# A change to a kernel

A Trainium2 kernel in raw Bass. Each change is traced through the code before it is run; then its result is given, and at the end why.

## The inputs

From the reference program:

~~~python
kernel_name = 'mk_macaron_d1_jaxref_r4_4f53df'
_drawn_inputs = setup_inputs
def setup_inputs(seed: int=0):
    np.random.seed(seed)
    _w = jnp.asarray
    def _L0_attn_setup():
        import jax, jax.numpy as jnp
        import numpy as np
        B, S, D, H, R = (8, 256, 256, 8, 32)
        DH = D // H
        def _lowrank(xh, U, V, b):
            t = jnp.einsum('bshd,hrd->bshr', xh, V)
            return jnp.einsum('bshr,hdr->bshd', t, U) + b
        key = jax.random.key(seed)
        ks = jax.random.split(key, 10)
        p = lambda k, shape: jax.random.normal(k, shape, dtype=jnp.float32) * 0.02
        return {'x': jax.random.normal(ks[0], (B, S, D), dtype=jnp.float32), 'Uq': p(ks[1], (H, DH, R)), 'Vq': p(ks[2], (H, R, DH)), 'bq': p(ks[3], (H, DH)), 'Uk': p(ks[4], (H, DH, R)), 'Vk': p(ks[5], (H, R, DH)), 'bk': p(ks[6], (H, DH)), 'Uv': p(ks[7], (H, DH, R)), 'Vv': p(ks[8], (H, R, DH)), 'bv': p(ks[9], (H, DH))}
    _L0_attn_in = _L0_attn_setup()
    def _L0_ffn_setup():
        import math
        import jax, jax.numpy as jnp
        import numpy as np
        B, T, D = (4, 1024, 256)
        H = 16
        HD = D // H
        CAP = int(1024 * 0.125)
        DFF = int(D * 4 * 2 / 3)
        EPS = 1e-06
        def rmsnorm(x, g):
            return x * jax.lax.rsqrt(jnp.mean(x * x, axis=-1, keepdims=True) + EPS) * g
        key = jax.random.key(seed)
        ks = jax.random.split(key, 9)
        s = lambda k, shape: jax.random.normal(k, shape, jnp.float32) * 0.02
        return {'x': jax.random.normal(ks[0], (B, T, D), jnp.float32), 'w_router': s(ks[1], (D,)), 'W_qkv': s(ks[2], (3 * D, D)), 'W_out': s(ks[3], (D, D)), 'g1': jnp.ones((D,), jnp.float32), 'g2': jnp.ones((D,), jnp.float32), 'W1': s(ks[4], (DFF, D)), 'W2': s(ks[5], (DFF, D)), 'W3': s(ks[6], (D, DFF))}
    _L0_ffn_in = _L0_ffn_setup()
    _d = {'L0_attn_x': _L0_attn_in['x'], 'L0_attn_Uq': _L0_attn_in['Uq'], 'L0_attn_Vq': _L0_attn_in['Vq'], 'L0_attn_bq': _L0_attn_in['bq'], 'L0_attn_Uk': _L0_attn_in['Uk'], 'L0_attn_Vk': _L0_attn_in['Vk'], 'L0_attn_bk': _L0_attn_in['bk'], 'L0_attn_Uv': _L0_attn_in['Uv'], 'L0_attn_Vv': _L0_attn_in['Vv'], 'L0_attn_bv': _L0_attn_in['bv'], 'L0_ffn_w_router': _L0_ffn_in['w_router'], 'L0_ffn_W_qkv': _L0_ffn_in['W_qkv'], 'L0_ffn_W_out': _L0_ffn_in['W_out'], 'L0_ffn_g1': _L0_ffn_in['g1'], 'L0_ffn_g2': _L0_ffn_in['g2'], 'L0_ffn_W1': _L0_ffn_in['W1'], 'L0_ffn_W2': _L0_ffn_in['W2'], 'L0_ffn_W3': _L0_ffn_in['W3']}
    _x0 = _d['L0_attn_x']
    _d['L0_attn_x'] = jax.random.normal(jax.random.fold_in(jax.random.key(seed), 1), (8, 2048, 256), dtype=_x0.dtype)
    del _x0
    return _d
def setup_inputs(seed=0):
    import zlib
    import numpy as np
    out = dict(_drawn_inputs(seed))
    spreads = {'L0_ffn_g1': (1.0, 0.6), 'L0_ffn_g2': (1.0, 0.6)}
    factors = {'L0_attn_Uq': 8.0,
     'L0_attn_Vq': 8.0,
     'L0_attn_bq': 8.0,
     'L0_attn_Uk': 8.0,
     'L0_attn_Vk': 8.0,
     'L0_attn_Uv': 8.0,
     'L0_attn_Vv': 8.0,
     'L0_attn_bv': 4.111,
     'L0_ffn_w_router': 8.0,
     'L0_ffn_W_qkv': 8.0,
     'L0_ffn_W_out': 8.0,
     'L0_ffn_W1': 8.0,
     'L0_ffn_W2': 8.0,
     'L0_ffn_W3': 8.0}
    for name, (base, spread) in spreads.items():
        noise = np.random.default_rng([zlib.crc32(name.encode()), seed]).standard_normal(out[name].shape)
        drawn = base * np.exp(spread * noise) if base else spread * noise
        out[name] = jnp.asarray(drawn.astype(out[name].dtype))
    for name, factor in factors.items():
        out[name] = (out[name] * factor).astype(out[name].dtype)
    return out
~~~

## The kernel

This version passes the check below. Parts that the changes do not touch are left out, as marked.

~~~python
from contextlib import ExitStack, contextmanager
import concourse.bass as bass
from concourse import mybir
P = 128
F32 = mybir.dt.float32
F32R = mybir.dt.float32r
U32 = mybir.dt.uint32
I32 = mybir.dt.int32
ALU = mybir.AluOpType
ACT = mybir.ActivationFunctionType
AX = mybir.AxisListType
B, S, D = 8, 2048, 256
T = S // P
H, DH = 8, 32
HG = P // DH
NG = H // HG
# ... lines 17 to 24 left out
class Chain:
    def __init__(self, engine, semaphore, base=0):
        self.engine, self.semaphore, self.base, self.n = engine, semaphore, base, 0
    def step(self, instruction):
        self.n += 1
        instruction.then_inc(self.semaphore, 1)
        self.engine.wait_ge(self.semaphore, self.base + self.n)
        return instruction
@contextmanager
def cleared_semaphores(nc):
    used = []
    yield used
    nc.clear_and_free_semaphores(used)
    nc.all_engine_barrier()
def score_pass(nc, tag, x, add, w_router, y, scores):
    adding = add is not None
# ... lines 41 to 44 left out
    HALF = TG // 2
    OWN = 14
    with ExitStack() as ctx:
        used = ctx.enter_context(cleared_semaphores(nc))
        def sb(name, shape, dt=F32):
            return ctx.enter_context(nc.sbuf_tensor(f"{tag}_{name}", shape, dt))
        def sem(name):
            handle = nc.alloc_semaphore(f"{tag}_{name}")
            used.append(handle)
            return handle
        xb = sb("x", [P, NBUF, TG, D])
        ab = sb("add", [P, NBUF, TG, D]) if adding else None
# ... lines 57 to 66 left out
        pt = ctx.enter_context(nc.psum_tensor(f"{tag}_pt", [P, P], F32))
        pw = ctx.enter_context(nc.psum_tensor(f"{tag}_pw", [P, 512], F32))
# ... lines 69 to 86 left out
        block = ctx.enter_context(nc.Block())
        @block.sync
        def _(sp):
            def load(b, half):
                k = b % NBUF
                rows = slice(b * ROWS + half * HALF * P, b * ROWS + (half + 1) * HALF * P)
                tiles = slice(half * HALF, (half + 1) * HALF)
                sp.dma_start(xb[:, k, tiles], x[rows, :].rearrange("(t p) d -> p t d", p=P)).then_inc(x_in[2 * k + half], 16)
                if adding:
                    sp.dma_start(ab[:, k, tiles], add[rows, :].rearrange("(t p) d -> p t d", p=P)
                                 ).then_inc(a_in[2 * k + half], 16)
            load(0, 0)
            sp.dma_start(w[:], w_router.partition_broadcast(P)).then_inc(w_in, 16)
            load(0, 1)
            for b in range(1, GROUPS):
                if b >= NBUF:
                    sp.wait_ge(products_done, (b - NBUF + 1) * TG)
                    sp.wait_ge(y_half_done, (b - NBUF + 1) * 2)
                load(b, 0)
                load(b, 1)
        @block.gpsimd
        def _(pool):
            nc.gpsimd.memset(ones[:], 1.0).then_inc(id_ready, 1)
            pool.wait_ge(id_ready, 1)
            nc.gpsimd.affine_select(out=ident[:], in_=ones[:], compare_op=ALU.is_equal, fill=0.0, base=0,
                                    pattern=[[-1, P]], channel_multiplier=1).then_inc(id_ready, 1)
            if adding:
                for b in range(GROUPS):
                    k = b % NBUF
                    for q in range(TG // 4):
                        half = q // (HALF // 4)
                        pool.wait_ge(x_in[2 * k + half], b // NBUF * 16 + 16)
                        pool.wait_ge(a_in[2 * k + half], b // NBUF * 16 + 16)
                        t4 = slice(4 * q, 4 * q + 4)
                        nc.gpsimd.tensor_tensor(xb[:, k, t4], xb[:, k, t4], ab[:, k, t4], ALU.add).then_inc(added, 1)
        @block.vector
        def _(dve):
# ... lines 124 to 126 left out
            def affine_step(b, n):
# ... lines 128 to 134 left out
                elif n == 1:
                    nc.vector.tensor_tensor(v[1], me, mo, ALU.subtract).then_inc(dve_own, 1)
# ... lines 137 to 177 left out
                elif n == 16:
                    dve.wait_ge(dve_own, own + 14)
                    nc.vector.tensor_tensor(sall[:, b, :], v[2], v[3], ALU.subtract).then_inc(scores_done, 1)
# ... lines 181 to 199 left out
        @block.scalar
        def _(act):
            act.wait_ge(w_in, 16)
            nc.scalar.copy(pw[:, 0:D], w[:]).then_inc(w_copied, 1)
            for b in range(GROUPS):
                k = b % NBUF
                act.wait_ge(var_ready, b + 1)
                nc.scalar.activation(sm[:, k, 6, :], sm[:, k, 5, :], ACT.Sqrt).then_inc(std_ready, 1)
                act.wait_ge(affine_ready, b + 1)
                if b >= NBUF:
                    act.wait_ge(y_out[k], b // NBUF * 32)
                for half in range(2):
                    for t in range(half * HALF, half * HALF + HALF):
                        last = nc.scalar.activation(yb[:, k, t, :], xb[:, k, t, :], ACT.Identity,
                                                    scale=sm[:, k, 0, t:t + 1], bias=sm[:, k, 1, t:t + 1])
                    last.then_inc(y_half_done, 1)
                    act.wait_ge(y_half_done, 2 * b + half + 1)
                    rows = slice(b * ROWS + half * HALF * P, b * ROWS + (half + 1) * HALF * P)
                    act.dma_start(y[rows, :].rearrange("(t p) d -> p t d", p=P),
                                  yb[:, k, half * HALF:half * HALF + HALF]).then_inc(y_out[k], 16)
            act.wait_ge(transposed, 1)
            nc.scalar.copy(sT[:], pt[:]).then_inc(sT_done, 1)
            act.wait_ge(sT_done, 1)
            act.dma_start(scores, sT[:]).then_inc(s_out, 16)
            act.wait_ge(s_out, 16)
            for k in range(NBUF):
                act.wait_ge(y_out[k], 32 * len(range(k, GROUPS, NBUF)))
        @block.tensor
        def _(pe):
            pe.wait_ge(id_ready, 2)
            pe.wait_ge(scores_done, GROUPS)
            nc.tensor.transpose(pt[:], sall[:].rearrange("p b t -> p (b t)"), ident[:]).then_inc(transposed, 1)
class FfnWeights:
    COUNT = 8 * 16
    def __init__(self, nc, tag, ctx, w_qkvT, w_outT, g1, g2, w1T, w2T, w3T):
        NC = D // P
        def sb(name, shape):
            return ctx.enter_context(nc.sbuf_tensor(f"{tag}_{name}", shape, F32))
        self.sources = (w_qkvT, w_outT, w1T, w2T, w3T, g1, g2)
        self.tiles = (sb("wqkv", [P, NC, 3 * D]), sb("wout", [P, NC, D]), sb("w1", [P, NC, DFF]),
                      sb("w2", [P, NC, DFF]), sb("w3", [P, DFF_TILES, D]), sb("gain", [P, 2, NC]))
        used = ctx.enter_context(cleared_semaphores(nc))
        self.loaded = nc.alloc_semaphore(f"{tag}_loaded")
        used.append(self.loaded)
    def load(self, queue):
        w_qkvT, w_outT, w1T, w2T, w3T, g1, g2 = self.sources
        wqkv, wout, w1, w2, w3, gain = self.tiles
        full = DFF // P
        queue.dma_start(wqkv[:], w_qkvT.rearrange("(c p) n -> p c n", p=P)).then_inc(self.loaded, 16)
        queue.dma_start(wout[:], w_outT.rearrange("(c p) n -> p c n", p=P)).then_inc(self.loaded, 16)
        queue.dma_start(w1[:], w1T.rearrange("(c p) n -> p c n", p=P)).then_inc(self.loaded, 16)
        queue.dma_start(w2[:], w2T.rearrange("(c p) n -> p c n", p=P)).then_inc(self.loaded, 16)
        queue.dma_start(w3[:, 0:full, :], w3T[0:full * P, :].rearrange("(c p) n -> p c n", p=P)
                        ).then_inc(self.loaded, 16)
# ... lines 254 to 259 stand in the diff
    L = S // QUARTERS
    with ExitStack() as ctx:
        used = ctx.enter_context(cleared_semaphores(nc))
        def sb(name, shape, dt=F32):
            return ctx.enter_context(nc.sbuf_tensor(f"{tag}_{name}", shape, dt))
        def sem(name):
            handle = nc.alloc_semaphore(f"{tag}_{name}")
            used.append(handle)
            return handle
# ... lines 269 to 283 left out
        before = sb("before", [P, 2, Q])
# ... lines 285 to 287 left out
        pt = ctx.enter_context(nc.psum_tensor(f"{tag}_pt", [P, 2, Q], F32))
        prow = ctx.enter_context(nc.psum_tensor(f"{tag}_prow", [P, B], F32))
        loaded = sem("loaded")
# ... lines 291 to 296 left out
        zeroed = sem("zeroed")
# ... lines 298 to 303 left out
        block = ctx.enter_context(nc.Block())
        @block.sync
        def _(sp):
            sp.dma_start(sc[:], scores.rearrange("(q t) p -> q (t p)", q=Q)).then_inc(loaded, 16)
            weights.load(sp)
            sp.wait_ge(tops_done, 1)
            sp.dma_start(top_dram.rearrange("(q c) -> q c", q=Q), top[:]).then_inc(top_out, 16)
            sp.wait_ge(top_out, 16)
            sp.dma_start(all_top[:].rearrange("p q c -> p (q c)"), top_dram.partition_broadcast(P)
                         ).then_inc(all_top_in, 16)
        @block.gpsimd
        def _(pool):
            nc.gpsimd.memset(ones[:], 1.0).then_inc(consts, 1)
            nc.gpsimd.iota(ints[:, 0:Q], pattern=[[L, Q]], base=0, channel_multiplier=0).then_inc(consts, 1)
            nc.gpsimd.iota(ints[:, Q:2 * Q], pattern=[[0, Q]], base=0, channel_multiplier=1).then_inc(consts, 1)
            nc.gpsimd.iota(ints[:, 2 * Q:2 * Q + CAP], pattern=[[1, CAP]], base=0, channel_multiplier=0
                           ).then_inc(consts, 1)
            pool.wait_ge(consts, 4)
            nc.gpsimd.affine_select(out=ident[:], in_=ones[:], compare_op=ALU.is_equal, fill=0.0, base=0,
                                    pattern=[[-1, Q]], channel_multiplier=1).then_inc(consts, 1)
            nc.gpsimd.tensor_copy(floats[:], ints[:]).then_inc(consts, 1)
        CONSTS = 6
        @block.vector
        def _(dve):
            nc.vector.memset(before[:], 0.0).then_inc(zeroed, 1)
            own = Chain(dve, own_done)
            dve.wait_ge(loaded, 16)
# ... lines 331 to 344 left out
            dve.wait_ge(zeroed, 1)
# ... lines 346 to 368 left out
            nc.vector.tensor_copy(picked, prow[:]).then_inc(picked_done, 1)
            dve.wait_ge(picked_done, 1)
        @block.tensor
        def _(pe):
            pe.wait_ge(consts, CONSTS)
            pe.wait_ge(tops_done, 1)
            pe.wait_ge(indices_done, 1)
            nc.tensor.transpose(pt[:, 0, :], top[:], ident[:])
            nc.tensor.transpose(pt[:, 1, :], indexf[:], ident[:]).then_inc(transposed, 1)
            pe.wait_ge(rows_done, 1)
            for b in range(B):
                pe.wait_ge(is_rank_done, b + 1)
                for j in range(QUARTERS):
                    q = b * QUARTERS + j
# ... lines 383 to 389 stand in the diff
    NC = D // P
    GH = P // FD
    ATT_SCALE = float(FD) ** -0.5
    DVE_HEADS = 6
    with ExitStack() as ctx:
        used = ctx.enter_context(cleared_semaphores(nc))
        def sb(name, shape, dt=F32):
            return ctx.enter_context(nc.sbuf_tensor(f"{tag}_{name}", shape, dt))
        def sem(name):
            handle = nc.alloc_semaphore(f"{tag}_{name}")
            used.append(handle)
            return handle
        wqkv, wout, w1, w2, w3, gain = weights.tiles
        weights_in = weights.loaded
        WEIGHTS = weights.COUNT
# ... lines 405 to 434 left out
        ps = ctx.enter_context(nc.psum_tensor(f"{tag}_ps", [P, 8, 512], F32))
# ... lines 436 to 493 left out
        block = ctx.enter_context(nc.Block())
        @block.gpsimd
        def _(pool):
            for i in range(ROUNDS):
                for b in range(i * NB, i * NB + NB):
                    rows = bass.IndirectOffsetOnAxis(ap=picked[:, b:b + 1], axis=0)
# ... lines 500 to 522 left out
            for i in range(ROUNDS):
# ... lines 524 to 529 left out
                        rowsum[:, s, DVE_HEADS:FH].unsqueeze(2).to_broadcast([P, FH - DVE_HEADS, P]),
                        ALU.mult).then_inc(pool_probs_done, 1)
                for s in range(NB):
                    pool.wait_ge(row_done, at(s))
                    nc.gpsimd.indirect_dma_start(
# ... lines 535 to 542 stand in the diff
                                             AX.X, ALU.add))
            dve.wait_ge(weights_in, WEIGHTS)
            def c(i, n):
                return sm[:, i, n, :]
            def newton(i, r, var, scratch, out, done):
# ... lines 548 to 552 left out
            for i in range(ROUNDS):
# ... lines 554 to 563 left out
                own.step(nc.vector.tensor_tensor(c(i, 1), me, mo, ALU.subtract))
# ... lines 565 to 650 left out
        @block.scalar
        def _(act):
            act.wait_ge(weights_in, WEIGHTS)
            def norms(i):
# ... lines 655 to 659 left out
                for s in range(NB):
                    nc.scalar.activation(xh[:, i * NB + s, :], xs[:, i * NB + s, :], ACT.Identity, scale=sm[:, i, 7, s:s + 1],
                                         bias=sm[:, i, 10, s:s + 1]).then_inc(xh_done, 1)
# ... lines 663 to 667 left out
            for i in range(ROUNDS):
# ... lines 669 to 682 left out
                for s in range(NB):
                    act.wait_ge(max_done, at(s))
                    for h in range(FH):
                        last = nc.scalar.activation(att[:, s, h], att[:, s, h], ACT.Exp, scale=ATT_SCALE,
                                                    bias=rowmax[:, s, h:h + 1], accum_out=rowsum[:, s, h:h + 1])
# ... lines 688 to 712 left out
        @block.tensor
        def _(pe):
            pe.wait_ge(weights_in, WEIGHTS)
            pe.wait_ge(consts, 6)
            for i in range(ROUNDS):
# ... lines 718 to 787 left out
                def up(f):
# ... lines 789 to 791 left out
                    for which, w in enumerate((w1, w2)):
# ... lines 793 to 804 left out
                            last.then_inc(down_done, 1)
                up(0)
                up(1)
                for f in range(DFF_TILES):
# ... lines 809 to 815 stand in the diff
            return ctx.enter_context(nc.sbuf_tensor(f"{tag}_{name}", shape, dt))
        def sem(name):
            handle = nc.alloc_semaphore(f"{tag}_{name}")
            used.append(handle)
# ... lines 820 to 845 stand in the diff
        stats_done = sem("stats_done")
        dve_own = sem("dve_own")
        var_ready = sem("var_ready")
        std_ready = sem("std_ready")
        affine_ready = sem("affine_ready")
        xh_done = sem("xh_done")
        turned = sem("turned")
        xT_copied = sem("xT_copied")
        qk_done = sem("qk_done")
        v_done = sem("v_done")
# ... lines 856 to 865 stand in the diff
        def _(pool):
            nc.gpsimd.memset(ones[:], 1.0).then_inc(consts, 1)
            pool.wait_ge(consts, 1)
            nc.gpsimd.affine_select(out=ident[:], in_=ones[:], compare_op=ALU.is_equal, fill=0.0, base=0,
# ... lines 870 to 884 stand in the diff
            def store(i, k, n):
                at = (i * 2 + k) * NQ + n + 1
# ... lines 887 to 898 stand in the diff
                for k in range(2):
                    for n in range(NQ):
                        store(i, k, n)
                    load(i + 1, k)
            for k in range(2):
# ... lines 904 to 914 stand in the diff
            def statistics(k, loads, tiles):
                dve.wait_ge(x_in[k], loads * 16)
                for t in tiles:
                    nc.vector.bn_stats(stats[:, k, t, :], xb[:, k, t, :]).then_inc(stats_done, 1)
            def variances(b, k, first_batch=False):
# ... lines 920 to 926 left out
                own.step(nc.vector.tensor_tensor(c[1], me, mo, ALU.subtract))
# ... lines 928 to 944 left out
            scales(0, 0)
            def pair(i, last_pair=False):
                for k in range(2):
                    b = i * 2 + k
# ... lines 949 to 968 stand in the diff
                        if k == 0 or not last_pair:
                            if n < 2:
                                statistics(1 - k, i + 1 + k, range(n * T // 2, (n + 1) * T // 2))
                            if n == 1:
                                variances(b + 1, 1 - k)
                            if n == 2:
                                scales(b + 1, 1 - k)
            with dve.Fori(0, B // 2 - 1) as i:
                pair(i)
# ... lines 978 to 984 stand in the diff
            def normal(b, k, n):
                if n == 0:
                    act.wait_ge(affine_ready, b + 1)
                for t in range(n * TQ, (n + 1) * TQ):
                    nc.scalar.activation(xb[:, k, t, :], xb[:, k, t, :], ACT.Identity,
                                         scale=sm[:, k, 6, t:t + 1], bias=sm[:, k, 7, t:t + 1]).then_inc(xh_done, 1)
            roots(0, 0)
            normal(0, 0, 0)
            def pair(i, last_pair=False):
                for k in range(2):
                    b = i * 2 + k
                    for n in range(NQ):
                        at = b * NQ + n
                        act.wait_ge(turned, at + 1)
                        for g in range(NG):
                            nc.scalar.copy(xT[:, n % 2, g, :], pT[:, g, :]).then_inc(xT_copied, 1)
                        if n + 1 < NQ:
# ... lines 1002 to 1011 stand in the diff
            with act.Fori(0, B // 2 - 1) as i:
                pair(i)
            pair(B // 2 - 1, last_pair=True)
# ... lines 1015 to 1021 stand in the diff
                    last = nc.tensor.matmul(pT[:, at // 512, at % 512:at % 512 + P], facV[:, n, g, :],
                                            facU[:, n, g, :], start=True, stop=True)
            last.then_inc(w_done, 1)
            pe.wait_ge(w_copied, 2)
            def turn(b, k, n):
                for t in range(TQ):
                    if t == 0 or n == 0:
                        pe.wait_ge(xh_done, b * T + n * TQ + TQ)
                    for g in range(NG):
                        last = nc.tensor.transpose(pT[:, g, t * P:(t + 1) * P],
                                                   xb[:, k, n * TQ + t, g * P:(g + 1) * P], ident[:])
                last.then_inc(turned, 1)
            turn(0, 0, 0)
            def pair(i, last_pair=False):
                for k in range(2):
                    b = i * 2 + k
                    for n in range(NQ):
                        at = b * NQ + n
                        pe.wait_ge(xT_copied, at * NG + NG)
                        for m in range(2 * NG):
                            pe.wait_ge(lo_done, (at - 1) * 4 + m + 1) if n > 0 else pe.wait_ge(lo_done, at * 4)
                            nc.tensor.matmul(pqk[:, m, :], w[:, m // NG, m % NG, :], xT[:, n % 2, m % NG, :],
                                             start=True, stop=True).then_inc(qk_done, 1)
                        if n + 1 < NQ:
# ... lines 1046 to 1049 left out
                        for t in range(TQ):
                            for g in range(NG):
# ... lines 1052 to 1068 left out
def score_banks(tiles, per_cyc):
    users = [w for j in range(tiles) for w in ((j, "m") if j == TURN_MAX_IN * per_cyc + 1 else (j,))]
    order, last, laps = list(range(RINGS)), {}, []
    for lap in range(3):
        bank, after = {}, {}
# ... lines 1074 to 1086 left out
def attend(nc, tag, qk, v_dram, out):
# ... lines 1088 to 1091 left out
    TILES = NC * HG
    FOURS = TILES // HG
    BU = NG * NU
    HI_AT = (0, DH, 2 * DH, 3 * DH)
    SHIFT_AT = (3 * DH, 3 * DH, 3 * DH, 2 * DH)
    LAST_ROW = (3 * DH + 1, 3 * DH + 1, 3 * DH + 1, 4 * DH)
    HI_ROWS = ((0, 0, 1), (DH, 1, 2), (2 * DH, 2, 3), (3 * DH, 3, 4))
    Q_LO_ROWS = ((DH, 0, 1), (0, 1, 4))
    K_LO_ROWS = ((2 * DH, 0, 2), (DH, 2, 4))
# ... lines 1101 to 1104 left out
    SCALE = float(DH) ** -0.5
    dma_sources = [a for a, _ in DMA_PAIRS]
# ... lines 1107 to 1113 left out
    with ExitStack() as ctx:
        used = ctx.enter_context(cleared_semaphores(nc))
        def sb(name, shape, dt=F32):
            return ctx.enter_context(nc.sbuf_tensor(f"{tag}_{name}", shape, dt))
        def psum(name, shape):
            return ctx.enter_context(nc.psum_tensor(f"{tag}_{name}", shape, F32))
        def sem(name):
            handle = nc.alloc_semaphore(f"{tag}_{name}")
            used.append(handle)
            return handle
        qs = sb("qs", [P, NQB, HG, UQ], F32R)
        ks = sb("ks", [P, NG, HG, S], F32R)
        v = sb("v", [P, NG, NC, P])
        probs = sb("probs", [P, RING, HG, UQ])
        pool_sum = sb("pool_sum", [P, 2, HG, UQ])
        max_copy = sb("max_copy", [P, 2, 512])
        part_max = sb("part_max", [P, HG, QT, QT])
        neg_max = sb("neg_max", [P, HG * QT])
        max_row = sb("max_row", [HG * QT, P], F32R)
# ... lines 1133 to 1136 left out
        rz = sb("rz", [P, QT, HG])
        o = sb("o", [P, 2, QT, HG, DH])
        ps_max = psum("ps_max", [P, HG, 512])
# ... lines 1140 to 1146 left out
        k_in = [sem(f"k_in{n}") for n in range(NG)]
        v_in = [sem(f"v_in{n}") for n in range(NG)]
# ... lines 1149 to 1157 left out
        scores = sem("scores")
# ... lines 1159 to 1171 left out
        block = ctx.enter_context(nc.Block())
        @block.sync
        def _(sp):
            def load_q(b, un):
                g, u, k = un // NU, un % NU, un % NQB
                src = qk[bass.ds(b, 1)].rearrange("a part g (h d) s -> part g d (a h) s", h=HG)
                cols = slice(u * UQ, (u + 1) * UQ)
                for to, first, end in HI_ROWS:
                    sp.dma_start(qs[to:to + DH, k, first:end].bitcast(F32), src[0, g, :, first:end, cols]
                                 ).then_inc(q_in[k], 16)
                for to, first, end in Q_LO_ROWS:
                    sp.dma_start(qs[to:to + DH, k, first:end].bitcast(F32), src[1, g, :, first:end, cols]
                                 ).then_inc(q_in[k], 16)
                for to, first, end in K_LO_ROWS:
                    sp.dma_start(qs[to:to + DH, k, first:end].bitcast(F32), src[0, g, :, first:end, cols]
                                 ).then_inc(q_in[k], 16)
            K_PIECES = [(part, *piece) for part, rows in ((0, HI_ROWS), (0, Q_LO_ROWS), (1, K_LO_ROWS)) for piece in rows]
            def load_k(b, g, pieces):
                src = qk[bass.ds(b, 1)].rearrange("a part g (h d) s -> part g d (a h) s", h=HG)
                for part, to, first, end in pieces:
                    sp.dma_start(ks[to:to + DH, g, first:end].bitcast(F32), src[part, NG + g, :, first:end]
                                 ).then_inc(k_in[g], 16)
            def load_v(b, g, half):
                first = half * NC // 2
                sp.dma_start(v[:, g, first:first + NC // 2],
                             v_dram[bass.ds(b * S + first * P, S // 2), g * P:(g + 1) * P]
# ... lines 1198 to 1202 left out
            def row_of_max(unit, un):
                sp.wait_ge(max_row_done, unit + 1)
                for first, end in ((0, HG - 1), (HG - 1, HG)):
# ... lines 1206 to 1221 left out
            def batch(b, first_batch=False, last=False):
                for un in range(BU):
                    unit = b * BU + un
                    if un + 3 < BU or not last:
                        sp.wait_ge(scores, unit * TILES)
# ... lines 1227 to 1260 left out
        def _(pool):
# ... lines 1262 to 1270 left out
            def batch(b, first_batch=False):
                for un in range(BU):
# ... lines 1273 to 1280 left out
                    for n in range(ADDS):
# ... lines 1282 to 1289 left out
                        else:
                            pool.wait_ge(exp_done, unit * TILES + c * HG + HG)
# ... lines 1292 to 1305 left out
        def _(dve):
            odd_one = slice(SHIFT_AT[HG - 1], SHIFT_AT[HG - 1] + DH)
            nc.vector.memset(ks[odd_one, :, HG - 1].bitcast(F32), 0.0).then_inc(zero_rows, 1)
            nc.vector.memset(qs[odd_one, :, HG - 1].bitcast(F32), 0.0).then_inc(zero_rows, 1)
            def part_max_of(unit, n, first_unit=False):
# ... lines 1311 to 1314 left out
                nc.vector.reduce_max(part_max[:, 0:HG - 1, t, c], ps_max[:, 0:HG - 1], AX.X).then_inc(three_max_done, 1)
                dve.wait_ge(max_copied, unit * FOURS + n + 1)
                nc.vector.reduce_max(part_max[:, HG - 1:HG, t, c], max_copy[:, n % 2:n % 2 + 1], AX.X).then_inc(part_max_done, 1)
# ... lines 1318 to 1332 left out
            def batch(b, first_batch=False, last=False):
                def normalize(prev, un_close):
# ... lines 1335 to 1339 left out
                    nc.vector.tensor_tensor(
                        o[:, k], ps_close.rearrange("p (t h d) -> p t h d", t=QT, h=HG),
                        rz[:].unsqueeze(3).to_broadcast([P, QT, HG, DH]), ALU.mult).then_inc(o_done, 1)
# ... lines 1343 to 1361 left out
        @block.scalar
        def _(act):
            def copy_max(unit, n, first_unit=False):
# ... lines 1365 to 1367 left out
                nc.scalar.copy(max_copy[:, n % 2], ps_max[:, HG - 1]).then_inc(max_copied, 1)
            def row_of_max(unit, bank, first_unit=False):
# ... lines 1370 to 1372 left out
                nc.scalar.copy(max_row[:], ps_s[0:HG * QT, bank, 0:P]).then_inc(max_row_done, 1)
# ... lines 1374 to 1378 left out
            def batch(b, first_batch=False, last=False):
                for un in range(BU):
# ... lines 1381 to 1403 left out
                    for j in range(TILES):
                        c, h = divmod(j, HG)
                        if h == 0 and (carry or c >= RING):
                            free(c)
                        act.wait_ge(scores, unit * TILES + j + 1)
# ... lines 1409 to 1416 left out
                        if h == HG - 1:
# ... lines 1418 to 1428 left out
        @block.tensor
        def _(pe):
            def scores_for_max(unit, un, n, first_unit=False):
# ... lines 1432 to 1435 left out
                for h in range(HG):
                    rows = slice(HI_AT[h], HI_AT[h] + DH)
# ... lines 1438 to 1440 left out
            def turn_max(unit, bank):
                pe.wait_ge(neg_max_done, unit + 1)
                nc.tensor.transpose(ps_s[0:HG * QT, bank, 0:P], neg_max[:], ident[:]).then_inc(max_turned, 1)
# ... lines 1444 to 1453 left out
            def batch(b, first_batch=False, last=False):
                for un in range(BU):
# ... lines 1456 to 1459 left out
                    def pv(n, k, c):
                        if c == 0 and carry:
                            pe.wait_ge(oT_done, n)
                        for h in range(HG):
                            last = nc.tensor.matmul(ps_acc[h * DH:(h + 1) * DH, :],
                                                    v[:, k // NU, c, h * DH:(h + 1) * DH], probs[:, c % RING, h],
                                                    start=(c == 0), stop=(c == NC - 1))
                        last.then_inc(pv_done, 1)
                    def close_z(n, k):
                        if k == (un - 1) % BU:
                            after_last("z")
                        for c in RAW_CHUNKS:
                            for h in range(HG):
                                nc.tensor.matmul(ps_close[h * DH:(h + 1) * DH, :], ones[:, 0:DH], probs[:, c % RING, h],
                                                 start=(c == RAW_CHUNKS[0]), stop=False)
                        pe.wait_ge(pool_added, n * ADDS + ADDS)
                        for h in range(HG):
                            last = nc.tensor.matmul(ps_close[h * DH:(h + 1) * DH, :], ones[:, 0:DH],
# ... lines 1478 to 1505 left out
                    def score(j):
                        c, h = divmod(j, HG)
                        rows = slice(0, LAST_ROW[h])
                        after_last(j)
                        nc.tensor.matmul(ps_s[:, BANK[j]], ks[rows, g, h, c * P:(c + 1) * P], qs[rows, un % NQB, h, :],
                                         start=True, stop=True).then_inc(scores, 1)
                    def max_four(n):
# ... lines 1513 to 1516 left out
                        if n == 0:
                            pe.wait_ge(q_in[ahead % NQB], (b * (BU // NQB) + ahead // NQB + 1) * LOADS)
                            if ahead % NU == 0:
                                pe.wait_ge(k_in[ahead // NU % NG], (b + ahead // BU + 1) * LOADS)
# ... lines 1521 to 1557 left out
def macaron_block(nc, x, qU, qVt, qb, kU, kVt, kb, vU, vVt, vb, w_router, w_qkvT, w_outT, g1, g2, w1T, w2T, w3T,
                  out):
    after_ffn = nc.dram_tensor("after_ffn", [B * S, D], F32).ap()
    attention = nc.dram_tensor("attention", [B * S, D], F32).ap()
    scores = nc.dram_tensor("router_scores", [P, P], F32).ap()
    qk = nc.dram_tensor("qk_parts", [B, 2, 2 * NG, P, S], F32).ap()
# ... lines 1564 to 1575 stand in the diff
            score_pass(nc, "s2", after_ffn, attention, w_router, out, scores)
            pick_tokens(nc, "t2", scores, picked[:], weights)
            routed_ffn(nc, "f2", after_ffn, attention, picked[:], weights, out)
def kernel(L0_attn_x, L0_attn_Uq, L0_attn_Vq, L0_attn_bq, L0_attn_Uk, L0_attn_Vk, L0_attn_bk, L0_attn_Uv, L0_attn_Vv,
           L0_attn_bv, L0_ffn_w_router, L0_ffn_W_qkv, L0_ffn_W_out, L0_ffn_g1, L0_ffn_g2, L0_ffn_W1, L0_ffn_W2,
# ... lines 1581 to 1588 left out
    arrays = {
        "x": np.ascontiguousarray(np.asarray(L0_attn_x).reshape(B * S, D)),
        "qU": turned(L0_attn_Uq), "qV": np.ascontiguousarray(L0_attn_Vq), "qb": columns(L0_attn_bq),
        "kU": turned(L0_attn_Uk), "kV": np.ascontiguousarray(L0_attn_Vk), "kb": columns(L0_attn_bk),
        "vU": turned(L0_attn_Uv), "vV": np.ascontiguousarray(L0_attn_Vv),
        "vb": np.ascontiguousarray(np.asarray(L0_attn_bv).reshape(D)),
        "w_router": np.ascontiguousarray(L0_ffn_w_router),
# ... lines 1596 to 1600 left out
    args = [nc.dram_tensor(f"in_{n}", a.shape, mybir.dt.from_np(a.dtype), kind="ExternalInput").ap()
# ... lines 1602 to 1606 left out
~~~

## The check

Each version is built for the chip and then run in the instruction-level simulator with its race detector on. The run must end, and the outputs must be finite and agree with the reference within bounds. A version can fail by a data race, a semaphore race, a deadlock, NaN or inf, wrong values, a read of memory that it has not written, or a refusal by the build. The simulator fills memory that was never written with NaN and refuses most reads of bytes that still belong to an earlier tile.

## Change 1, to the kernel above

~~~diff
--- before.py
+++ after.py
@@ -254,6 +254,33 @@
         queue.dma_start(w3[0:DFF - full * P, full, :], w3T[full * P:DFF, :]).then_inc(self.loaded, 16)
         queue.dma_start(gain[:, 0, :], g1).then_inc(self.loaded, 16)
         queue.dma_start(gain[:, 1, :], g2).then_inc(self.loaded, 16)
+class Factors:
+    COUNT = (2 * 3 * H + 3) * 16
+    def __init__(self, nc, tag, ctx, lowrank, biases, v_bias):
+        def sb(name, shape):
+            return ctx.enter_context(nc.sbuf_tensor(f"{tag}_{name}", shape, F32))
+        self.sources = (lowrank, biases, v_bias)
+        self.tiles = (sb("facV", [P, 3, NG, P]), sb("facU", [P, 3, NG, P]), sb("bias", [P, 2, NG]), sb("vb", [P, D]))
+        used = ctx.enter_context(cleared_semaphores(nc))
+        self.zeroed = nc.alloc_semaphore(f"{tag}_zeroed")
+        self.loaded = nc.alloc_semaphore(f"{tag}_loaded")
+        used.extend((self.zeroed, self.loaded))
+    def clear(self, engine):
+        facV, facU, _, _ = self.tiles
+        engine.memset(facV[:], 0.0).then_inc(self.zeroed, 1)
+        engine.memset(facU[:], 0.0).then_inc(self.zeroed, 1)
+    def load(self, queue):
+        lowrank, biases, v_bias = self.sources
+        facV, facU, bias, vb = self.tiles
+        queue.wait_ge(self.zeroed, 2)
+        for n, (u, vt) in enumerate(lowrank):
+            for h in range(H):
+                r = (h % HG) * DH
+                queue.dma_start(facV[r:r + DH, n, h // HG, r:r + DH], vt[h]).then_inc(self.loaded, 16)
+                queue.dma_start(facU[r:r + DH, n, h // HG, r:r + DH], u[h]).then_inc(self.loaded, 16)
+        for n in range(2):
+            queue.dma_start(bias[:, n, :], biases[n]).then_inc(self.loaded, 16)
+        queue.dma_start(vb[:], v_bias.partition_broadcast(P)).then_inc(self.loaded, 16)
 def pick_tokens(nc, tag, scores, picked, weights):
     QUARTERS = 4
     Q = B * QUARTERS
@@ -383,7 +410,7 @@
                     last = nc.tensor.matmul(prow[:, b:b + 1], is_rank[:, q, :], rowT[:, q:q + 1], start=(j == 0),
                                             stop=(j == QUARTERS - 1))
             last.then_inc(ordered, 1)
-def routed_ffn(nc, tag, x, add, picked, weights, y):
+def routed_ffn(nc, tag, x, add, picked, weights, y, factors=None):
     adding = add is not None
     NB = 4
     ROUNDS = B // NB
@@ -535,8 +562,14 @@
                         out=y, out_offset=bass.IndirectOffsetOnAxis(ap=picked[:, at(s) - 1:at(s)], axis=0),
                         in_=row[:, s, :], in_offset=None).then_inc(row_out, 16)
             pool.wait_ge(row_out, B * 16)
+        if factors is not None:
+            @block.sync
+            def _(sp):
+                factors.load(sp)
         @block.vector
         def _(dve):
+            if factors is not None:
+                factors.clear(nc.vector)
             dve.wait_ge(consts, 6)
             own = Chain(dve, dve_own)
             own.step(nc.vector.tensor_reduce(parity[:], head_of[:].rearrange("p (a two) -> p two a", two=2),
@@ -809,7 +842,7 @@
                     if f + 2 < DFF_TILES:
                         up(f + 2)
                     down(f)
-def project(nc, tag, x, lowrank, biases, v_bias, qk, v_dram):
+def project(nc, tag, x, factors, qk, v_dram):
     with ExitStack() as ctx:
         used = ctx.enter_context(cleared_semaphores(nc))
         def sb(name, shape, dt=F32):
@@ -820,26 +853,22 @@
             return handle
         NQ = 4
         TQ = T // NQ
-        facV = sb("facV", [P, 3, NG, P])
-        facU = sb("facU", [P, 3, NG, P])
+        NS = 4
+        facV, facU, bias, vb = factors.tiles
         w = sb("w", [P, 3, NG, P])
-        bias = sb("bias", [P, 2, NG])
-        vb = sb("vb", [P, D])
         ones = sb("ones", [P, P])
         ident = sb("ident", [P, P])
         xb = sb("x", [P, 2, T, D])
         stats = sb("stats", [P, 2, T, 6])
         sm = sb("small", [P, 2, 8, T])
         xT = sb("xT", [P, 2, NG, TQ * P])
-        hi = sb("hi", [P, 2, 2 * NG, TQ * P], F32R)
-        lo = sb("lo", [P, 2, 2 * NG, TQ * P], F32R)
-        v = sb("v", [P, 2, TQ, D])
+        hi = sb("hi", [P, NS, 2 * NG, TQ * P], F32R)
+        lo = sb("lo", [P, NS, 2 * NG, TQ * P], F32R)
+        v = sb("v", [P, NS, TQ, D])
         pT = ctx.enter_context(nc.psum_tensor(f"{tag}_pT", [P, NG, 512], F32))
         pqk = ctx.enter_context(nc.psum_tensor(f"{tag}_pqk", [P, 2 * NG, 512], F32))
         pv = ctx.enter_context(nc.psum_tensor(f"{tag}_pv", [P, 2, 512], F32))
         consts = sem("consts")
-        zeroed = sem("zeroed")
-        factors_in = sem("factors_in")
         w_done = sem("w_done")
         w_copied = sem("w_copied")
         x_in = [sem(f"x_in{k}") for k in range(2)]
@@ -856,10 +885,9 @@
         hi_done = sem("hi_done")
         lo_done = sem("lo_done")
         v_copied = sem("v_copied")
-        hi_out = [sem(f"hi_out{k}") for k in range(2)]
-        lo_out = [sem(f"lo_out{k}") for k in range(2)]
-        v_out = [sem(f"v_out{k}") for k in range(2)]
-        FACTORS = 2 * 3 * H * 16 + 3 * 16
+        hi_out = [sem(f"hi_out{k}") for k in range(NS)]
+        lo_out = [sem(f"lo_out{k}") for k in range(NS)]
+        v_out = [sem(f"v_out{k}") for k in range(NS)]
         OWN = 10
         block = ctx.enter_context(nc.Block())
         @block.gpsimd
@@ -870,15 +898,6 @@
                                     pattern=[[-1, P]], channel_multiplier=1).then_inc(consts, 1)
         @block.sync
         def _(sp):
-            sp.wait_ge(zeroed, 2)
-            for n, (u, vt) in enumerate(lowrank):
-                for h in range(H):
-                    r = (h % HG) * DH
-                    sp.dma_start(facV[r:r + DH, n, h // HG, r:r + DH], vt[h]).then_inc(factors_in, 16)
-                    sp.dma_start(facU[r:r + DH, n, h // HG, r:r + DH], u[h]).then_inc(factors_in, 16)
-            for n in range(2):
-                sp.dma_start(bias[:, n, :], biases[n]).then_inc(factors_in, 16)
-            sp.dma_start(vb[:], v_bias.partition_broadcast(P)).then_inc(factors_in, 16)
             def load(i, k):
                 src = x[bass.ds((i * 2 + k) * S, S), :].rearrange("(t p) d -> p t d", p=P)
                 sp.dma_start(xb[:, k], src).then_inc(x_in[k], 16)
@@ -887,12 +906,12 @@
                 tok = slice(n * TQ * P, (n + 1) * TQ * P)
                 dst = qk[bass.ds(i * 2 + k, 1)].rearrange("a part g c s -> part c (a g) s")
                 sp.wait_ge(hi_done, at * 4)
-                sp.dma_start(dst[0, :, :, tok], hi[:, n % 2].bitcast(F32)).then_inc(hi_out[n % 2], 16)
+                sp.dma_start(dst[0, :, :, tok], hi[:, n % NS].bitcast(F32)).then_inc(hi_out[n % NS], 16)
                 sp.wait_ge(lo_done, at * 4)
-                sp.dma_start(dst[1, :, :, tok], lo[:, n % 2].bitcast(F32)).then_inc(lo_out[n % 2], 16)
+                sp.dma_start(dst[1, :, :, tok], lo[:, n % NS].bitcast(F32)).then_inc(lo_out[n % NS], 16)
                 sp.wait_ge(v_copied, at * 2)
                 sp.dma_start(v_dram[bass.ds((i * 2 + k) * S + n * TQ * P, TQ * P), :]
-                             .rearrange("(t p) d -> p t d", p=P), v[:, n % 2]).then_inc(v_out[n % 2], 16)
+                             .rearrange("(t p) d -> p t d", p=P), v[:, n % NS]).then_inc(v_out[n % NS], 16)
             load(0, 0)
             load(0, 1)
             with sp.Fori(0, B // 2 - 1) as i:
@@ -904,11 +923,9 @@
                 for n in range(NQ):
                     store(B // 2 - 1, k, n)
             for s in (*hi_out, *lo_out, *v_out):
-                sp.wait_ge(s, B * NQ // 2 * 16)
+                sp.wait_ge(s, B * NQ // NS * 16)
         @block.vector
         def _(dve):
-            nc.vector.memset(facV[:], 0.0).then_inc(zeroed, 1)
-            nc.vector.memset(facU[:], 0.0).then_inc(zeroed, 1)
             dve.wait_ge(w_done, 1)
             nc.vector.tensor_copy(w[:, 0:2].rearrange("p n g c -> p (n g c)"), pT[:, 0, :]).then_inc(w_copied, 1)
             nc.vector.tensor_copy(w[:, 2].rearrange("p g c -> p (g c)"), pT[:, 1, 0:NG * P]).then_inc(w_copied, 1)
@@ -949,20 +966,16 @@
                     for n in range(NQ):
                         at = b * NQ + n
                         dve.wait_ge(hi_done, at * 4)
-                        if n >= 2:
-                            dve.wait_ge(lo_out[n % 2], (i * 2 + k) * 32 + (n // 2) * 16)
-                            dve.wait_ge(v_out[n % 2], (i * 2 + k) * 32 + (n // 2) * 16)
-                        else:
-                            dve.wait_ge(lo_out[n % 2], (i * 2 + k) * 32)
-                            dve.wait_ge(v_out[n % 2], (i * 2 + k) * 32)
+                        dve.wait_ge(lo_out[n], b * 16)
+                        dve.wait_ge(v_out[n], b * 16)
                         for m in range(2 * NG):
                             dve.wait_ge(hi_done, at * 4 + m + 1)
                             nc.vector.scalar_tensor_tensor(
-                                lo[:, n % 2, m], pqk[:, m, :], bias[:, m // NG, m % NG:m % NG + 1],
-                                hi[:, n % 2, m].bitcast(F32), ALU.add, ALU.subtract).then_inc(lo_done, 1)
+                                lo[:, n % NS, m], pqk[:, m, :], bias[:, m // NG, m % NG:m % NG + 1],
+                                hi[:, n % NS, m].bitcast(F32), ALU.add, ALU.subtract).then_inc(lo_done, 1)
                         dve.wait_ge(v_done, at + 1)
                         for m in range(2):
-                            nc.vector.tensor_tensor(v[:, n % 2, 2 * m:2 * m + 2, :],
+                            nc.vector.tensor_tensor(v[:, n % NS, 2 * m:2 * m + 2, :],
                                                     pv[:, m, :].rearrange("p (t d) -> p t d", t=2),
                                                     vb[:].unsqueeze(1).to_broadcast([P, 2, D]), ALU.add
                                                     ).then_inc(v_copied, 1)
@@ -978,7 +991,6 @@
             pair(B // 2 - 1, last_pair=True)
         @block.scalar
         def _(act):
-            act.wait_ge(factors_in, FACTORS)
             def roots(b, k):
                 act.wait_ge(var_ready, b + 1)
                 nc.scalar.activation(sm[:, k, 4, :], sm[:, k, 3, :], ACT.Sqrt).then_inc(std_ready, 1)
@@ -1002,10 +1014,10 @@
                             normal(b, k, n + 1)
                         elif k == 0 or not last_pair:
                             normal(b + 1, 1 - k, 0)
-                        act.wait_ge(hi_out[n % 2], b * 32 + (n // 2) * 16)
+                        act.wait_ge(hi_out[n], b * 16)
                         for m in range(2 * NG):
                             act.wait_ge(qk_done, at * 4 + m + 1)
-                            nc.scalar.activation(hi[:, n % 2, m], pqk[:, m, :], ACT.Identity,
+                            nc.scalar.activation(hi[:, n % NS, m], pqk[:, m, :], ACT.Identity,
                                                  bias=bias[:, m // NG, m % NG:m % NG + 1]).then_inc(hi_done, 1)
                         if n == 2 and (k == 0 or not last_pair):
                             roots(b + 1, 1 - k)
@@ -1015,7 +1027,6 @@
         @block.tensor
         def _(pe):
             pe.wait_ge(consts, 2)
-            pe.wait_ge(factors_in, FACTORS)
             for n in range(3):
                 for g in range(NG):
                     at = (n * NG + g) * P
@@ -1564,12 +1575,14 @@
     v_dram = nc.dram_tensor("v_tokens", [B * S, D], F32).ap()
     ffn_weights = (w_qkvT, w_outT, g1, g2, w1T, w2T, w3T)
     with nc.sbuf_tensor("picked", [P, B], U32) as picked:
-        with ExitStack() as ctx:
-            weights = FfnWeights(nc, "w1", ctx, *ffn_weights)
-            score_pass(nc, "s1", x, None, w_router, after_ffn, scores)
-            pick_tokens(nc, "t1", scores, picked[:], weights)
-            routed_ffn(nc, "f1", x, None, picked[:], weights, after_ffn)
-        project(nc, "pr", after_ffn, [(qU, qVt), (kU, kVt), (vU, vVt)], [qb, kb], vb, qk, v_dram)
+        with ExitStack() as outer:
+            factors = Factors(nc, "lr", outer, [(qU, qVt), (kU, kVt), (vU, vVt)], [qb, kb], vb)
+            with ExitStack() as ctx:
+                weights = FfnWeights(nc, "w1", ctx, *ffn_weights)
+                score_pass(nc, "s1", x, None, w_router, after_ffn, scores)
+                pick_tokens(nc, "t1", scores, picked[:], weights)
+                routed_ffn(nc, "f1", x, None, picked[:], weights, after_ffn, factors)
+            project(nc, "pr", after_ffn, factors, qk, v_dram)
         attend(nc, "at", qk, v_dram, attention)
         with ExitStack() as ctx:
             weights = FfnWeights(nc, "w2", ctx, *ffn_weights)
~~~

### Trace

1. The diff in order.
   - New class `Factors`: SBUF `facV`, `facU` [P,3,NG,P], `bias` [P,2,NG], `vb` [P,D]; semaphores `zeroed` and `loaded`; methods `clear` and `load`; `COUNT` = (2·3·8+3)·16.
   - `routed_ffn` gains `factors=None`, a sync block that calls `factors.load(sp)`, and `factors.clear(nc.vector)` at the head of the vector block.
   - `project` takes `factors`. Its own `facV`, `facU`, `bias`, `vb`, `zeroed` and `factors_in` go. `hi`, `lo`, `v` grow from 2 to NS=4 slots, and so do their out semaphores.
   - `project` sync: the factor loads go, stores index `n % NS`, and the final wait becomes `B * NQ // NS * 16`.
   - `project` vector: the memsets go, the slot waits change. Scalar and tensor: each `wait_ge(factors_in, FACTORS)` goes, and the `hi_out` wait changes.
   - `macaron_block`: an outer stack holds `factors` around the f1 pass and `project`.

2. Slot counts in `project`. NQ=4 and NS=4, so `n % NS` = n and each slot is stored once per batch.
   - b=0, n=0: `act.wait_ge(hi_out[0], 0)`, first use, passes.
   - b=1, n=3: the wait is 16, met by batch 0's store of slot 3.
   - b=7, n=2: the wait is 112 = seven stores.
   - The final wait is 8·4//4·16 = 128 = 8 stores·16. The counts agree for `hi_out`, `lo_out` and `v_out`. At most one store per slot semaphore is outstanding, since store b of a slot waits on `hi_done` from activations, and on `lo_done` and `v_copied` from VectorE instructions, that themselves waited for b·16. No two in-flight DMAs share a partial count there.

3. Can ACT overwrite `hi[:, n]` while DVE still reads the prior batch's value in `scalar_tensor_tensor`? ACT waits for `qk_done` at*4+m+1. PE issues that matmul only after `lo_done` reaches at least at*4 for n=0, or (at-1)*4+m+1 otherwise. With b=1, n=1 (at=5), m=0: `lo_done` ≥ 17, while batch 0's slot 1 finished at `lo_done` = 8. The read is over before the write.

4. Zeroing and loading. DVE issues two memsets, each incrementing `zeroed`; SP runs `queue.wait_ge(self.zeroed, 2)` before any load. The value 2 needs both increments, so full-tile zeros precede the block writes. For h=0, r=0 the load writes facV[0:32, n, 0, 0:32]; for h=5, r=32 it writes facV[32:64, n, 1, 32:64]. The blocks are disjoint across h and n, and `bias` and `vb` are separate tensors. Nothing collides among the 51 DMAs.

5. Does the early allocation alias a tensor in use? `factors` is created in `outer` before `weights` and released after `project`, so its SBUF range stays owned throughout. The names carry the tag `lr`, distinct from `w1`, `s1`, `t1`, `f1` and `pr`. Closed.

6. Space in `project`, per partition in bytes: facV, facU, w 9216; bias and vb 1040; ones and ident 1024; x 32768; stats 768; small 1024; xT 8192; hi and lo 65536; v 16384; picked 32. The sum is 135984, well under about 208 KiB. The f1 pass grows by 7184 bytes; its total cannot be formed from the printed lines. PSUM is unchanged.

7. Operands. `memset` on VectorE to SBUF fp32 is legal. The factor DMAs are fp32 DRAM to SBUF from SP with unit-stride last dims in SBUF, as before the move. `facV` and `facU` remain matmul operands, `bias` a per-partition operand, `vb` a broadcast tensor.

8. Who orders the loads with their readers? All 51 DMAs end with `.then_inc(self.loaded, 16)`, a total of 816, equal to `Factors.COUNT`. The SP block in `routed_ffn` is only `factors.load(sp)`, with no wait after it. The removed lines in `project` were `act.wait_ge(factors_in, FACTORS)` and `pe.wait_ge(factors_in, FACTORS)`, and no line replaces either with `factors.loaded`. Could a left-out line wait? Those lines are untouched by the diff, and neither the parameter `factors` nor its `loaded` existed before it, so none can name that semaphore. `weights_in` in `routed_ffn` is `weights.loaded`, a different semaphore.

9. Could another edge stand in? `cleared_semaphores` for f1 ends in `nc.all_engine_barrier()`, after SP has issued the loads. The Trainium skill's DMA page says completion is what the full semaphore increment reports, and that issue on the same queue does not order completion. A barrier among engines therefore shows that SP issued the loads, not that the bytes landed. The passing code treats DMA outputs that way too: `act.wait_ge(s_out, 16)`, `pool.wait_ge(row_out, B * 16)` and the final `sp.wait_ge(s, ...)` stand at block ends. f1's other waits concern `row_out` and weight loads, none of which follows the factor DMAs.

10. Could `x_in` cover it? `load(0, 0)` in `project` is issued on SP after the factor loads, and DVE waits on `x_in[k]`. The wait on it is DVE's, not PE's. PE's first reads need only `pe.wait_ge(consts, 2)`, which Pool's memset and affine_select supply. No edge reaches them.

11. The first meeting point. PE in `project`, n=0, g=0: `nc.tensor.matmul(pT[:, 0, 0:128], facV[:, 0, 0, :], facU[:, 0, 0, :])` reads bytes that the h=0..3 DMAs write, with nothing between. Later, ACT reads `bias` for `hi` and DVE reads `bias` and `vb`. In simulated time the loads probably finish long before, since they start at f1's beginning, so values would likely be right; the missing order remains on every schedule.

12. At the close of `outer`, `nc.clear_and_free_semaphores(used)` clears `loaded`, whose increments no engine ever awaited. An unordered clear against increments is a semaphore fault, but this clear comes after `project` and so after the PE read.

13. Weighing. Slot rotation, store counts, zeroing order and the `project` space all hold. The write of `facV`/`facU` by DMA against the PE read has no ordering wait, is certain on every schedule, and is met before the clear of `loaded`. The forecast is a data race reported at the first factor matmul of `project`; the remaining doubt is whether the block end counts outstanding DMAs as finished, which no printed line shows.

Verdict before the run: it fails with a data race (chance of passing: 10 in 100).

### Result

The version failed with a data race.

~~~text
RaceCondition: Single-core race (core 0)
READ(lr_facU) without proper synchronization with prior op WRITE(lr_facU) that updates lr_loaded to 32, but this READ only waited on lr_loaded >= 0. The prior op is SDMA packets on HWDGE queue of SP (qSPDynamicHW) engines 0,1,2,3,4,5,6,7,8,9,10,11,12,13,14,15 (#29 on engine 0).
Prior Instruction I-1418 :  SP DMACopy out=[dt.float32@lr_facU_set:[[768, 32], [1, 32]]] in=[dt.float32@in_qU_set:[[32, 32], [1, 32]]] queue=qSPDynamicHW mode=Copy oob_is_err=True cce_op=AluOpType.bypass single_packet=False ant_dge_precooked=True  update:S[lr_loaded]+=16
Current Instruction I-4037 :  PE Matmult wait:S[pr_consts]>=2 out=[dt.float32@pr_pT_set:[[1024, 128], [1, 128]]] in=[dt.float32@lr_facU_set:[[768, 128], [1, 128]], dt.float32@lr_facV_set:[[768, 128], [1, 128]]] start_tensor_calc=True stop_tensor_calc=True tile_size=(128, 128) tile_position=(0, 0) 
~~~

## Trying a fix

Steps 8 to 11 found this: I-1418 is the `in_qU` load of `lr_facU` that takes `lr_loaded` to 32; I-4037, PE's first factor matmul, waits only on `pr_consts` >= 2. PE and ACT in `project` need waits on `factors.loaded` for all 816; DVE follows through them.

~~~diff
--- before.py
+++ after.py
@@ -992,4 +992,5 @@
         @block.scalar
         def _(act):
+            act.wait_ge(factors.loaded, factors.COUNT)
             def roots(b, k):
                 act.wait_ge(var_ready, b + 1)
@@ -1028,4 +1029,5 @@
         def _(pe):
             pe.wait_ge(consts, 2)
+            pe.wait_ge(factors.loaded, factors.COUNT)
             for n in range(3):
                 for g in range(NG):
~~~

The 48 block loads, two bias loads and one `vb` load give 51·16 = 816, so both waits can be met and cover every DMA. DVE's reads follow `w_done` and `hi_done`, and the clear of `loaded` now follows awaited increments. The four-slot rotation reuses each slot only after b·16. The remaining risk is a fault in the new slot code, which the first run did not reach, or f1's SBUF lifetime. Chance of passing: 90 in 100.

The patched version passed the check.

The pass confirms that full-count waits on PE and ACT close the race, with the early loads and four slots kept; no chip ran it. The cause's "PE and ACT in `project` need waits" overstates ACT's part: ACT first reads `bias` after `act.wait_ge(qk_done, at * 4 + m + 1)`, which already follows PE's wait. By the code PE's wait is enough; no run tested it alone.

## Why change 1 failed

The Trainium skill's DMA page gives the rule: only the full completion count shows that all of a transfer's data has landed. A barrier among engines after SP's issue of the loads does not supply that count. Before the change, the `factors_in` waits on ACT and PE supplied that count inside `project`. Nothing bars the same stale read on a chip, though the early start makes it unlikely in time (not run).

The trace in hindsight. The forecast of the trace was right. Step 8 decided it by pairing the removed waits with the missing `factors.loaded` wait, and step 11 placed the first meeting point.

Step 9 is false where it says "f1's other waits concern `row_out` and weight loads": printed f1 lines also wait on `consts` and `max_done`. None of the printed ones waits on `factors.loaded`, so the finding stands. Step 9 also spoke for left-out f1 lines.

The doubt of step 13, whether the block end finishes outstanding DMAs, is settled for these SP loads: it does not for this checker.

The clear of `loaded` in step 12 was never reached, since the run stopped at the earlier read. In the patched version PE and ACT await the full count before `outer` closes.

To carry over. When a DMA load issued on SP is moved into an earlier phase or given another semaphore, check that each engine reading the loaded tile still has, directly or through another engine, a wait for the full count of the semaphore that the load now increments; an engine barrier after the issue does not supply it.
